# A change to a kernel

A Trainium2 kernel in raw Bass. Each change is traced through the code before it is run; then its result is given, and at the end why.

## The inputs

From the reference program:

~~~python
kernel_name = 'mk_flamingo_gated_d2_seqx_r8_daa9d4'
~~~

The reference program's inputs, by name, type and shape:

~~~text
x: float32 [16, 64, 256]
ctx_2048: float32 [16, 64, 256]
g_xattn: float32 [2]
g_ffn: float32 [2]
L0_xattn_ln_w: float32 [256]
L0_xattn_ln_b: float32 [256]
L0_xattn_wq: float32 [2048, 256]
L0_xattn_wq_scale: float32 []
L0_xattn_q_in_scale: float32 [256]
L0_xattn_wqx: float32 [2048, 256]
L0_xattn_wqx_scale: float32 []
L0_xattn_qx_in_scale: float32 [256]
L0_xattn_wk: float32 [1024, 256]
L0_xattn_wk_scale: float32 []
L0_xattn_k_in_scale: float32 [256]
L0_xattn_wv: float32 [1024, 256]
L0_xattn_wv_scale: float32 []
L0_xattn_v_in_scale: float32 [256]
L0_xattn_w_kv_x: float32 [2048, 256]
L0_xattn_qln_w: float32 [128]
L0_xattn_qln_b: float32 [128]
L0_xattn_kln_w: float32 [128]
L0_xattn_kln_b: float32 [128]
L0_xattn_qxln_w: float32 [128]
L0_xattn_qxln_b: float32 [128]
L0_xattn_kxln_w: float32 [128]
L0_xattn_kxln_b: float32 [128]
L0_xattn_wproj: float32 [256, 4096]
L0_xattn_proj_w_scale: float32 []
L0_xattn_proj_in_scale: float32 []
L0_xattn_proj_smooth: float32 [4096]
L0_ffn_router_w: float32 [32, 256]
L0_ffn_w_gate: float32 [32, 256, 96]
L0_ffn_w_up: float32 [32, 256, 96]
L0_ffn_w_down: float32 [32, 96, 256]
L1_xattn_gamma: float32 []
L1_ffn_gate_W_packed: int32 [2048, 128]
L1_ffn_gate_scales: float32 [2048, 8]
L1_ffn_up_W_packed: int32 [2048, 128]
L1_ffn_up_scales: float32 [2048, 8]
L1_ffn_down_W_packed: int32 [256, 1024]
L1_ffn_down_scales: float32 [256, 64]
~~~

## The kernel

This version passes the check below. Parts that the changes do not touch are left out, as marked.

~~~python
from contextlib import ExitStack
import numpy as np
import concourse.bass as bass
from concourse import mybir
ALU = mybir.AluOpType
ACT = mybir.ActivationFunctionType
AX = mybir.AxisListType
F32 = mybir.dt.float32
F32R = mybir.dt.float32r
BF16 = mybir.dt.bfloat16
U16 = mybir.dt.uint16
FP8 = mybir.dt.float8e4
I32 = mybir.dt.int32
P = 128
BATCH, SEQ, HID = 16, 64, 256
TOKENS = BATCH * SEQ
TILES = TOKENS // P
CH = HID // P
HEADS, GROUPS, HD = 16, 8, 128
HPG = HEADS // GROUPS
EPS = 1e-5
FP8_MAX = 448.0
V_LNW, V_LNB, V_IN, V_HLN, V_SMOOTH, V_SCALAR = 0, 2, 4, 12, 20, 52
S_WQ, S_WQX, S_WK, S_WV, S_PW, S_PI, S_GX0, S_GX1, S_GF0, S_GF1, S_GAMMA = range(V_SCALAR, V_SCALAR + 11)
# ... lines 25 to 30 stand in the diff
    for f in halves:
        for n in range(4 * f, 4 * f + 4):
            if ready is not None:
                dve.wait_ge(*ready(n))
# ... lines 35 to 38 left out
def row_rstd(nc, pool, mv, rstd, half_neg, stats_in, s0, chain, c0, halves=(0, 1)):
    for f in halves:
        cols = slice(4 * f, 4 * f + 4)
        pool.wait_ge(stats_in, s0 + 8 * f + 8)
        nc.gpsimd.tensor_scalar(rstd[:, cols], mv[:, cols, 1], 1.0, EPS, ALU.mult, ALU.add).then_inc(chain, 1)
        pool.wait_ge(chain, c0 + 2 * f + 1)
        nc.gpsimd.tensor_tensor(rstd[:, cols], rstd[:, cols], half_neg[:, cols], ALU.pow).then_inc(chain, 1)
def row_scale(nc, dve, x, h, mv, rstd, rstd_in, d0, done, halves=(0, 1)):
    for n in range(4 * halves[0], 4 * halves[-1] + 4):
        if n % 4 == 0:
            dve.wait_ge(rstd_in, d0 + 2 * (n // 4) + 2)
        nc.vector.tensor_scalar(h[:, n, :], x[:, n, :], mv[:, n, 0:1], rstd[:, n:n + 1],
                                ALU.subtract, ALU.mult).then_inc(done, 1)
def round_to_fp8(nc, chain, y, e, out):
    chain(nc.vector.tensor_scalar(y, y, -FP8_MAX, FP8_MAX, ALU.max, ALU.min))
    chain(nc.vector.tensor_scalar(e.bitcast(U16), y.bitcast(U16), 0x7F80, None, ALU.bitwise_and))
    chain(nc.vector.tensor_scalar(e, e, 2.0 ** -6, 24.0, ALU.max, ALU.mult))
    chain(nc.vector.tensor_tensor(y, y, e, ALU.add))
    chain(nc.vector.tensor_tensor(out, y, e, ALU.subtract))
def gated_attention(nc, k, a):
    x, ident, centre, vec, ps = k.x, k.ident, k.centre, k.vec, k.ps
    with ExitStack() as st:
        sb = lambda name, shape, dt: st.enter_context(nc.sbuf_tensor(name, shape, dt))
# ... lines 62 to 90 left out
        mx = sb("mx", [P, 2, 8], F32)
        total = sb("total", [P, 2, 8], F32)
        probs = sb("probs", [P, 2, 8, SEQ], F32)
# ... lines 94 to 98 left out
        names = ("x_in0", "x_in1", "c_in", "v_in", "ident_in", "centre_in", "stats_done", "row_std_done", "row_normed", "c_turned", "c_high",
# ... lines 100 to 102 left out
                 "tq_copied", "tk_copied", "scores_ready", "max_done", "shifted", "exp_done", "total_done",
# ... lines 104 to 122 left out
        def _(sp):
            def load_rows(g):
                if later(4 * g):
                    sp.wait_ge(s["wt_ready"], 4 * g)
                for j, name in enumerate(("wq", "wqx")):
                    src = a[name].rearrange("(g h d) i -> g d h i", h=HPG, d=HD)
                    sp.dma_start(w_rows[:, HPG * j:HPG * j + HPG, :], src[g]).then_inc(s["w_in"], 16)
                for j, (name, part) in enumerate((("wk", 0), ("w_kv_x", 0), ("w_kv_x", 1), ("wv", 0))):
                    src = a[name].rearrange("(r g d) i -> r g d i", g=GROUPS, d=HD)[part]
# ... lines 132 to 151 left out
        def _(pe):
            mm = nc.tensor.matmul
            def turn_weights(g, j, bank):
                if j == 0:
                    pe.wait_ge(s["w_in"], 96 * g + 96)
                c, half = divmod(j, 2)
                for b in range(4):
                    blk = 4 * half + b
                    last = mm(ps[:, bank, b * P:b * P + P], w_rows[:, blk, c * P:c * P + P],
# ... lines 161 to 170 left out
            def project(h, half, i, par):
                first, tokens = PROJ + 2 * (i % 2), slice((4 * half + i) * P, (4 * half + i) * P + P)
# ... lines 173 to 176 left out
                for bank, col, n, kind, wcol in ((0, 0, 256, 0, 0), (0, 256, 256, 1, 256), (1, 0, 128, 2, 512),
# ... lines 178 to 183 left out
                    for j, (c, left, w) in enumerate(steps):
                        last = mm(ps[:, first + bank, col:col + n], left[:, c, tokens], w[:, c, wcol:wcol + n],
# ... lines 186 to 195 left out
            def scores(u, half, r):
# ... lines 197 to 201 left out
                for b in range(8):
                    batch = 8 * half + b
                    last = mm(ps[:, S_BANK, b * SEQ:b * SEQ + SEQ], qT[:, r, batch].rearrange("p h s -> p (h s)"),
                              kT[:, r, batch * SEQ:batch * SEQ + SEQ], start=True, stop=True)
                last.then_inc(s["scores_ready"], 1)
            def turn_probs(u, half, r):
                pe.wait_ge(s["probs_ready"], 2 * u + r + 1)
                for pair in range(4):
                    last = nc.tensor.transpose(ps[:, PT_BANK, pair * P:pair * P + P],
                                               probs[:, r, 2 * pair:2 * pair + 2, :].rearrange("p b t -> p (b t)"), ident[:])
                last.then_inc(s["pt_ready"], 1)
            def values(u, half, r):
# ... lines 214 to 218 left out
                for j in range(2):
                    if r == 1:
                        pe.wait_ge(s["cat_taken0"], 2 * u + j + 1)
                    for q in range(2):
                        pair = 2 * j + q
                        col = (1 - r) * HD
# ... lines 225 to 329 left out
        def _(act):
            def weights_high(g, par, j, bank):
                c, half = divmod(j, 2)
                act.wait_ge(s["wt_ready"], 4 * g + j + 1)
                for col, n, scale in SCALED[half]:
                    dst = wt_hi[:, par, c, half * 512 + col:half * 512 + col + n]
# ... lines 336 to 372 left out
            def take(u, g):
# ... lines 374 to 378 left out
                for j in range(2):
                    act.wait_ge(s["pv_ready"], 4 * u + j + 3)
                    dst = y16[:, 1, :, j * 256:j * 256 + 256].rearrange("p h (b s) -> p b h s", b=4)
# ... lines 382 to 385 left out
            def exponent(u, r):
                act.wait_ge(s["shifted"], 2 * u + r + 1)
                nc.scalar.activation(probs[:, r], probs[:, r], ACT.Exp, scale=float(HD) ** -0.5).then_inc(s["exp_done"], 1)
            def probs_out(u, r):
# ... lines 390 to 392 left out
                for b in range(2):
                    rows = slice(64 * b, 64 * b + 64)
                    nc.scalar.copy(pT[rows, :, b, :], ps[rows, PT_BANK, :].rearrange("p (q m) -> p q m", q=4)
                                   ).then_inc(s["pt_copied"], 1)
            def step(g, par, half, attend=True, output=True, more=True):
                h = 2 * g + half
                u = h - 1
                def piece(n, bank):
# ... lines 401 to 459 left out
        def _(pool):
# ... lines 461 to 477 left out
            def normalise_probs(u, r):
                pool.wait_ge(s["rtotal_done"], 2 * u + r + 1)
                nc.gpsimd.tensor_tensor(probs[:, r], probs[:, r], total[:, r, :].unsqueeze(2).broadcast_to([P, 8, SEQ]),
                                        ALU.mult).then_inc(s["probs_ready"], 1)
# ... lines 482 to 496 left out
        def _(dve):
# ... lines 498 to 511 left out
            def weights_low(g, par, j, bank):
                c, half = divmod(j, 2)
                dve.wait_ge(s["wt_hi_done"], 4 * g + j + 1)
                for col, n, scale in SCALED[half]:
                    cols = slice(half * 512 + col, half * 512 + col + n)
                    dst, high, src = wt_lo[:, par, c, cols], wt_hi[:, par, c, cols].bitcast(F32), ps[:, bank, col:col + n]
# ... lines 518 to 523 left out
            def output_weights_low(g, j, bank):
                dve.wait_ge(s["wp_hi_done"], 2 * g + j + 1)
                nc.vector.tensor_tensor(wp_lo[:, HPG * j:HPG * j + HPG, :].rearrange("p h o -> p (h o)"), ps[:, bank, :],
                                        wp_hi[:, HPG * j:HPG * j + HPG, :].rearrange("p h o -> p (h o)").bitcast(F32),
                                        ALU.subtract).then_inc(s["wp_lo_done"], 1)
            def normalise(h, i):
# ... lines 530 to 534 left out
                nc.vector.tensor_tensor(qn[:, i % 2, 0:4, :], ps[:, bank, :].rearrange("p (h d) -> p h d", h=4),
                                        rstd[:, i % 2, 0:4].unsqueeze(2).broadcast_to([P, 4, HD]), ALU.mult)
                dve.wait_ge(s["v_copied"], n + 1)
                nc.vector.tensor_tensor(qn[:, i % 2, 4:6, :], ps[:, bank + 1, 0:256].rearrange("p (h d) -> p h d", h=2),
                                        rstd[:, i % 2, 4:6].unsqueeze(2).broadcast_to([P, 2, HD]), ALU.mult
                                        ).then_inc(s["normed"], 1)
            def queries(h, half, i):
                t = 4 * half + i
                dve.wait_ge(s["tq_ready"], 4 * h + i + 1)
                for r in range(2):
                    last = nc.vector.tensor_scalar(qT[:, r, 2 * t:2 * t + 2].rearrange("p b h s -> p h b s"),
                                                   ps[:, PROJ + 2 * (i % 2), 256 * r:256 * r + 256].rearrange("p (h b s) -> p h b s", h=HPG, b=2),
                                                   vec[:, V_HLN + 2 * r:V_HLN + 2 * r + 1],
                                                   vec[:, V_HLN + 2 * r + 1:V_HLN + 2 * r + 2], ALU.mult, ALU.add)
                last.then_inc(s["tq_copied"], 1)
            def shift(u, r):
                dve.wait_ge(s["scores_ready"], 2 * u + r + 1)
                scores = ps[:, S_BANK, :].rearrange("p (b t) -> p b t", b=8)
                nc.vector.tensor_reduce(mx[:, r, :], scores, AX.X, ALU.max).then_inc(s["max_done"], 1)
# ... lines 554 to 556 left out
                nc.vector.tensor_tensor(probs[:, r], scores, mx[:, r, :].unsqueeze(2).broadcast_to([P, 8, SEQ]),
                                        ALU.subtract).then_inc(s["shifted"], 1)
            def totals(u, r):
                dve.wait_ge(s["exp_done"], 2 * u + r + 1)
                nc.vector.tensor_reduce(total[:, r, :], probs[:, r], AX.X, ALU.add).then_inc(s["total_done"], 1)
                dve.wait_ge(s["total_done"], 2 * u + r + 1)
                nc.vector.reciprocal(total[:, r, :], total[:, r, :]).then_inc(s["rtotal_done"], 1)
            def take(u, g):
                if later(2 * u - 1):
                    dve.wait_ge(s["catq_ready"], 2 * u - 1)
                for j in range(2):
                    dve.wait_ge(s["pv_ready"], 4 * u + j + 1)
                    dst = y16[:, 0, :, j * 256:j * 256 + 256].rearrange("p h (b s) -> p b h s", b=4)
                    src = ps[:, CAT_BANK + j, :].rearrange("p (b h s) -> p b h s", b=4, h=HPG)
                    for h in range(HPG):
                        factor = r_smooth[:, 0, HPG * g + h:HPG * g + h + 1] if isinstance(g, int) else r_smooth[:, 0, bass.ds(HPG * g + h, 1)]
                        last = nc.vector.tensor_scalar(dst[:, :, h, :], src[:, :, h, :], factor, None, ALU.mult)
# ... lines 574 to 587 left out
            def add_outputs(v, half):
                for j in range(2):
                    dve.wait_ge(s["out_ready"], 2 * v + j + 1)
                    rows = acc[:, 4 * half + 2 * j:4 * half + 2 * j + 2, :].rearrange("p t o -> p (t o)")
                    nc.vector.tensor_tensor(rows, rows, ps[:, CAT_BANK + j, :], ALU.add).then_inc(s["out_added"], 1)
            def step(g, par, half, attend=True, output=True, more=True):
                h = 2 * g + half
                u, ug = h - 1, (g if half else g - 1)
                def piece(n, bank):
# ... lines 597 to 618 left out
                piece(0, PT_BANK)
# ... lines 620 to 622 left out
                piece(1, S_BANK)
# ... lines 624 to 627 left out
                piece(2, S_BANK)
            row_stats(nc, dve, x, stats, mv, s["stats_done"], 0, ready=lambda n: (s[f"x_in{n // 4}"], 16))
            dve.wait_ge(s["v_in"], 16)
            nc.vector.reciprocal(r_in[:], vec[:, V_IN:V_IN + 8]).then_inc(s["params_ready"], 1)
            nc.vector.reciprocal(r_smooth[:], vec[:, V_SMOOTH:V_SMOOTH + 2 * HEADS].rearrange("p (a h) -> p a h", a=2)
                                 ).then_inc(s["params_ready"], 1)
            for t in range(4):
                nc.vector.tensor_scalar(w_scale[:, CH * t:CH * t + CH], vec[:, V_IN + CH * t:V_IN + CH * t + CH],
                                        vec[:, S_WQ + t:S_WQ + t + 1], None, ALU.mult).then_inc(s["params_ready"], 1)
            row_scale(nc, dve, x, h_rows, mv, row_std, s["row_std_done"], 1, s["row_normed"])
            row_stats(nc, dve, h_rows, stats, mv, s["stats_done"], 2 * TILES, ready=lambda n: (s["row_normed"], n + 1))
            for j in range(2 * CH):
                half, c = divmod(j, CH)
                cols = slice(half * 512, half * 512 + 512)
                dve.wait_ge(s["c_high"], j + 1)
                nc.vector.tensor_tensor(ctx_lo[:, c, cols], ps[:, j, :], ctx_hi[:, c, cols].bitcast(F32), ALU.subtract
# ... lines 644 to 665 left out
            nc.vector.tensor_scalar(mx[:, 0, 0:1], vec[:, S_PW:S_PW + 1], vec[:, S_PI:S_PI + 1], k.gain[:, 0:1],
                                    ALU.mult, ALU.mult).then_inc(s["fin_step"], 1)
            dve.wait_ge(s["fin_step"], 1)
            dve.wait_ge(s["out_added"], 4 * GROUPS)
            nc.vector.scalar_tensor_tensor(x[:].rearrange("p t o -> p (t o)"), acc[:].rearrange("p t o -> p (t o)"),
                                           mx[:, 0, 0:1], x[:].rearrange("p t o -> p (t o)"), ALU.mult, ALU.add)
class TurnedNorm:
    def __init__(self, nc, k, st, name, interleaved):
        sb = lambda n, shape, dt: st.enter_context(nc.sbuf_tensor(name + n, shape, dt))
# ... lines 675 to 688 left out
    def vector_low(self, dve):
        nc, k = self.nc, self.k
        for j in range(2 * CH):
            half, c = divmod(j, CH)
            cols = slice(half * 512, half * 512 + 512)
            dve.wait_ge(self.high, j + 1)
            nc.vector.tensor_tensor(k.hT_lo[:, c, cols], k.ps[:, j, :], k.hT_hi[:, c, cols].bitcast(F32), ALU.subtract
                                    ).then_inc(self.low, 1)
    def tensor(self, pe):
        nc, k = self.nc, self.k
        for j in range(2 * CH):
            half, c = divmod(j, CH)
            pe.wait_ge(self.normed, 4 * half + 4)
            for t in range(4):
                rows = self.h[:, half * 4 + t, :]
                src = rows.rearrange("p (j c) -> p c j", c=CH)[:, c, :] if self.interleaved else rows[:, c * P:c * P + P]
                last = nc.tensor.transpose(k.ps[:, j, t * P:t * P + P], src, k.ident[:])
            last.then_inc(self.turned, 1)
    def scalar(self, act):
        nc, k = self.nc, self.k
        for j in range(2 * CH):
            half, c = divmod(j, CH)
            act.wait_ge(self.turned, j + 1)
            nc.scalar.copy(k.hT_hi[:, c, half * 512:half * 512 + 512], k.ps[:, j, :]).then_inc(self.high, 1)
# ... lines 713 to 718 stand in the diff
        self.nc, self.k, self.a = nc, k, a
        self.rows = sb("rows", [P, TILES, HID], F32)
        self.hi = sb("hi", [P, TILES, HID], F32R)
        self.lo = sb("lo", [P, TILES, HID], F32R)
        self.spread_in = sb("spread_in", [P, 16, P], F32)
        self.minus_in = sb("minus_in", [P, 2, P], F32)
# ... lines 725 to 731 stand in the diff
        a = self.a
        sp.dma_start(self.rows[:], a["ctx"].rearrange("b s d -> (b s) d").rearrange("(n p) d -> p n d", p=P)).then_inc(self.rows_in, 16)
        sp.dma_start(self.spread_in[:], a["spread"]).then_inc(self.spread_arrived, 16)
        sp.dma_start(self.minus_in[:], a["minus"]).then_inc(self.minus_arrived, 16)
    def scalar(self, act):
        act.wait_ge(self.rows_in, 16)
        self.nc.scalar.copy(self.hi[:], self.rows[:]).then_inc(self.high, 1)
# ... lines 739 to 743 left out
    def vector(self, dve):
        dve.wait_ge(self.high, 1)
        self.nc.vector.tensor_tensor(self.lo[:], self.rows[:], self.hi[:].bitcast(F32), ALU.subtract)
    def gpsimd(self, pool):
        nc = self.nc
        nc.gpsimd.memset(self.vmask[:], 0.0).then_inc(self.zeroed, 1)
        nc.gpsimd.memset(self.mx[:], 0.0)
# ... lines 751 to 757 stand in the diff
        sb = lambda n, shape, dt: st.enter_context(nc.sbuf_tensor("route_" + n, shape, dt))
        self.nc, self.k, self.a = nc, k, a
        E = EXPERTS
# ... lines 761 to 764 left out
        self.probs = sb("probs", [P, TILES, E], F32)
        self.rest = sb("rest", [P, TILES, E], F32)
        self.parts = sb("parts", [P, TILES, 3, E], BF16)
        self.col = sb("col", [P, TILES], F32)
        self.top = sb("top", [P, TILES, 8], F32)
        (self.r_in, self.split, self.logits_ready, self.shifted, self.exp_done, self.chain_step, self.parts_ready, self.rw_turned,
         self.rw_copied) = [st.enter_context(nc.semaphore("route_" + n)) for n in (
             "r_in", "split", "logits_ready", "shifted", "exp_done", "chain_step", "parts_ready", "rw_turned", "rw_copied")]
    def sync(self, sp):
        sp.dma_start(self.r_rows[:], self.a["router"]).then_inc(self.r_in, 16)
    def tensor_logits(self, pe):
        nc, k, E = self.nc, self.k, EXPERTS
        pe.wait_ge(self.split, 2)
        for n in range(TILES):
            steps = [(c, l, w) for c in range(CH) for l, w in ((k.hT_hi, self.r_hi), (k.hT_hi, self.r_lo), (k.hT_lo, self.r_hi))]
            for j, (c, left, w) in enumerate(steps):
# ... lines 781 to 790 left out
    def scalar_exponent(self, act):
        act.wait_ge(self.shifted, 1)
        self.nc.scalar.activation(self.probs[:], self.probs[:], ACT.Exp).then_inc(self.exp_done, 1)
# ... lines 794 to 796 left out
    def vector_split(self, dve):
# ... lines 798 to 802 left out
        nc.vector.tensor_tensor(self.r_lo[:], self.r_rows[:], self.r_hi[:].bitcast(F32), ALU.subtract).then_inc(self.split, 1)
    def vector_choose(self, dve):
        nc, probs, rest, top, col, parts, step = self.nc, self.probs, self.rest, self.top, self.col, self.parts, self.chain_step
# ... lines 806 to 813 left out
        chain(nc.vector.tensor_reduce(col[:], logits, AX.X, ALU.max))
        nc.vector.tensor_tensor(probs[:], logits, over(col[:]), ALU.subtract).then_inc(self.shifted, 1)
        dve.wait_ge(self.exp_done, 1)
        chain(nc.vector.tensor_reduce(col[:], probs[:], AX.X, ALU.add))
        chain(nc.vector.reciprocal(col[:], col[:]))
        chain(nc.vector.tensor_tensor(probs[:], probs[:], over(col[:]), ALU.mult))
        for n in range(TILES):
            ins = nc.vector.max(top[:, n, :], probs[:, n, :])
# ... lines 822 to 824 left out
        for n in range(TILES):
            nc.vector.match_replace(rest[:, n, :], top[:, n, :], probs[:, n, :], 0.0).then_inc(step, 1)
            n_step[0] += 1
        dve.wait_ge(step, n_step[0])
        chain(nc.vector.tensor_tensor(probs[:], probs[:], rest[:], ALU.subtract))
        chain(nc.vector.tensor_reduce(col[:], top[:], AX.X, ALU.add))
        chain(nc.vector.reciprocal(col[:], col[:]))
        chain(nc.vector.tensor_tensor(probs[:], probs[:], over(col[:]), ALU.mult))
        chain(nc.vector.tensor_copy(parts[:, :, 0, :], probs[:]))
        chain(nc.vector.tensor_tensor(probs[:], probs[:], parts[:, :, 0, :], ALU.subtract))
        chain(nc.vector.tensor_copy(parts[:, :, 1, :], probs[:]))
        chain(nc.vector.tensor_tensor(probs[:], probs[:], parts[:, :, 1, :], ALU.subtract))
        nc.vector.tensor_copy(parts[:, :, 2, :], probs[:]).then_inc(self.parts_ready, 1)
class FourBitWeights:
    WALL = 6 * 2 * P
    def __init__(self, nc, k, a, st):
        sb = lambda n, shape, dt: st.enter_context(nc.sbuf_tensor("ffn_" + n, shape, dt))
        self.nc, self.a = nc, a
        self.w_all = sb("w_all", [P, 2, self.WALL], F32)
        self.w_hi = sb("w_hi", [P, 2, self.WALL], F32R)
        self.w_lo = sb("w_lo", [P, 2, self.WALL], F32R)
# ... lines 846 to 851 left out
        self.s = {n: st.enter_context(nc.semaphore("ffn_" + n))
                  for n in ("w_in0", "w_in1", "unpack", "w_ready", "w_hi_done", "w_lo_done")}
# ... lines 854 to 859 left out
    def unpack(self, dve, j, b, part, free):
# ... lines 861 to 865 left out
        if part == 0:
            self.arrived(dve, j, b)
            if free:
                dve.wait_ge(s["w_lo_done"], 2 * j + b - 1)
# ... lines 870 to 876 left out
        for nibble in range(2):
            last = nc.vector.scalar_tensor_tensor(
                self.w_all[:, b, :].rearrange("p (a c n) -> p a c n", a=3, c=2)[:, :, nibble, :],
                self.values[:].bitcast(FP8).rearrange("p a (n c) -> p a c n", c=2)[:, :, nibble, :], 64.0,
                self.w_scales[:, b], ALU.mult, ALU.mult)
# ... lines 882 to 888 left out
        self.turn.vector_rows(dve, halves=(0,))
    def scalar_ahead(self, act):
        act.wait_ge(self.s["w_ready"], 1)
        self.nc.scalar.copy(self.w_hi[:, 0, :], self.w_all[:, 0, :]).then_inc(self.s["w_hi_done"], 1)
# ... lines 893 to 900 stand in the diff
    WG, WD = NBLK * P, NBLK * HID
    WALL = 2 * CH * WG + WD
    ps, x, ident = k.ps, k.x, k.ident
    func = ACT.Silu if moe else ACT.Gelu_apprx_tanh
    G_BANK, U_BANK, R_BANK, OUT = 0, 1, 2, 4
    with ExitStack() as st:
        sb = lambda n, shape, dt: st.enter_context(nc.sbuf_tensor(name + n, shape, dt))
        sem = lambda n: st.enter_context(nc.semaphore(name + n))
        if moe:
            w_all = sb("w_all", [P, 2, WALL], F32)
            w_hi = sb("w_hi", [P, 2, WALL], F32R)
            w_lo = sb("w_lo", [P, 2, WALL], F32R)
            pick = sb("pick", [3 * EXPERTS, 2, NBLK * P], BF16)
        else:
            w_all, w_hi, w_lo = k.ffn.w_all, k.ffn.w_hi, k.ffn.w_lo
# ... lines 916 to 925 left out
        s.update({n: sem(n) for n in ("w_in0", "w_in1", "w_hi_done", "w_lo_done")} if moe else k.ffn.s)
# ... lines 927 to 929 left out
        def _(sp):
            def load(j, b, free):
                if free:
                    sp.wait_ge(s["w_lo_done" if moe else "w_ready"], 2 * j + b - 1)
                if moe:
                    sp.dma_start(w_all[:, b, :], a["experts"][2 * j + b]).then_inc(s[f"w_in{b}"], 16)
# ... lines 936 to 952 left out
                    sp.dma_start(out_rows[:, 2 * q:2 * q + 2, :], x[:, 2 * q:2 * q + 2, :]).then_inc(s["stored"], 16)
                sp.wait_ge(s["stored"], 16 * (TILES // 2))
        @block.gpsimd
        def _(pool):
# ... lines 957 to 964 stand in the diff
                low(0, 1, False)
                k.context.gpsimd(pool)
            else:
                turn.gpsimd(pool, halves=(1,))
# ... lines 969 to 973 left out
        def _(pe):
            mm = nc.tensor.matmul
            turn.tensor(pe)
            pe.wait_ge(s["zeroed"], 1)
            for o in range(2 * CH):
                mm(ps[:, OUT + o, :], zero[:, 0:P], zero[:], start=True, stop=False, skip_group_check=True)
            def half_block(j, b, blk, half, first=False):
                v = 2 * NBLK * (2 * j + b) + 2 * blk + half
                tokens = slice(half * 512, half * 512 + 512)
                if blk == 0 and half == 0:
                    pe.wait_ge(s["w_lo_done"], 2 * j + b + 1)
                for sem_free, sem_ready, bank, base in (("act_done", "g_ready", G_BANK, 0), (used, "u_ready", U_BANK, CH * WG)):
                    if not first:
                        pe.wait_ge(s[sem_free], v)
                    steps = [(c, w, h) for c in range(CH) for w, h in ((w_hi, k.hT_hi), (w_lo, k.hT_hi), (w_hi, k.hT_lo))]
                    for n, (c, w, h) in enumerate(steps):
                        col = base + c * WG + blk * P
                        last = mm(ps[:, bank, :], w[:, b, col:col + P], h[:, c, tokens], start=(n == 0), stop=(n == len(steps) - 1))
                    last.then_inc(s[sem_ready], 1)
                if moe:
# ... lines 994 to 1000 left out
                    mm(ps[:, R_BANK, :], pick[:, b, blk * P:blk * P + P], k.rwT[:, tokens], start=True, stop=True
                       ).then_inc(s["r_ready"], 1)
            def down(j, b, blk, half):
                v = 2 * NBLK * (2 * j + b) + 2 * blk + half
                pe.wait_ge(s["in_lo_done"], v + 1)
                for o in range(CH):
                    for w, h in ((w_hi, in_hi), (w_lo, in_hi), (w_hi, in_lo)):
                        col = 2 * CH * WG + blk * HID + o * P
                        last = mm(ps[:, OUT + 2 * o + half, :], w[:, b, col:col + P], h[:, half, :],
# ... lines 1010 to 1028 left out
            for j in range(2 * CH):
                half, o = divmod(j, CH)
# ... lines 1031 to 1038 left out
        def _(act):
            def high(j, b, free):
# ... lines 1041 to 1046 left out
                nc.scalar.copy(w_hi[:, b, :], w_all[:, b, :]).then_inc(s["w_hi_done"], 1)
# ... lines 1048 to 1088 left out
            for j in range(2 * CH):
                half, o = divmod(j, CH)
# ... lines 1091 to 1094 left out
        def _(dve):
            def unit(j, b, blk, half, first):
# ... lines 1097 to 1101 left out
                if moe:
                    nc.vector.tensor_tensor(act_g[:, half, :], act_g[:, half, :], ps[:, U_BANK, :], ALU.mult).then_inc(s["gated"], 1)
                    dve.wait_ge(s["gated"], v + 1)
                    dve.wait_ge(s["r_ready"], v + 1)
                    nc.vector.tensor_tensor(inner[:, half, :], act_g[:, half, :], ps[:, R_BANK, :], ALU.mult).then_inc(s["inner_done"], 1)
                else:
                    nc.vector.tensor_tensor(inner[:, half, :], act_g[:, half, :], ps[:, U_BANK, :], ALU.mult).then_inc(s["inner_done"], 1)
                dve.wait_ge(s["in_hi_done"], v + 1)
                nc.vector.tensor_tensor(in_lo[:, half, :], inner[:, half, :], in_hi[:, half, :].bitcast(F32), ALU.subtract
# ... lines 1111 to 1137 left out
            for q in range(TILES // 2):
                dve.wait_ge(s["turned"], q + 1)
                rows = x[:, 2 * q:2 * q + 2, :].rearrange("p t o -> p (t o)")
                nc.vector.scalar_tensor_tensor(rows, ps[:, q, :], k.gain[:, gain:gain + 1], rows, ALU.mult, ALU.add
                                               ).then_inc(s["x_updated"], 1)
def mixture_of_experts(nc, k, a):
    k.context_stack = ExitStack()
    k.context = Context(nc, k, a, k.context_stack)
    with ExitStack() as st:
        sb = lambda n, shape, dt: st.enter_context(nc.sbuf_tensor("moe_" + n, shape, dt))
# ... lines 1148 to 1150 left out
        gated_mlp(nc, k, a, "moe_", moe=True, gain=2)
def nvfp4_mlp(nc, k, a):
    with ExitStack() as st:
        sb = lambda n, shape, dt: st.enter_context(nc.sbuf_tensor("ffn_" + n, shape, dt))
        k.hT_hi = sb("hT_hi", [P, CH, TOKENS], F32R)
        k.hT_lo = sb("hT_lo", [P, CH, TOKENS], F32R)
        gated_mlp(nc, k, a, "ffn_", moe=False, gain=3)
    k.late_stack.close()
    k.context_stack.close()
def channel_attention(nc, k, a):
    x, ident, vec, ps = k.x, k.ident, k.vec, k.ps
    k.late_stack = ExitStack()
    k.ffn = FourBitWeights(nc, k, a, k.late_stack)
    with ExitStack() as st:
        sb = lambda n, shape, dt: st.enter_context(nc.sbuf_tensor("ca_" + n, shape, dt))
# ... lines 1166 to 1169 left out
        gain = sb("gain", [P, 1], F32)
# ... lines 1171 to 1174 left out
        c_rows, c_hi, c_lo = k.context.rows, k.context.hi, k.context.lo
        spread, minus, mx, vmask = k.context.spread, k.context.minus, k.context.mx, k.context.vmask
        qk_rows = sb("qk_rows", [P, 2, 2, 2, HID], F32R)
        mT = sb("mT", [P, HID], F32R)
        probs = sb("probs", [P, 4, 512], F32)
        inv = sb("inv", [P, HID], F32)
        part = sb("part", [P, HID], F32)
        s = {n: sem(n) for n in ("stats_done", "rstd_step", "row_normed", "c_turned", "c_copied", "h_high", "rest_high", "h_low", "gain_ready",
                                 "rep_ready", "rep_copied", "a_ready", "a_reduced", "mt_ready", "mt_copied", "b_ready",
                                 "exp_done", "pv_done", "values_set", "inverted", "weighed", "out_taken")}
        A_BANK, B_BANK, REP_BANK, MT_BANK = 0, 2, 5, 6
        OUT_BANK = (4, 7)
# ... lines 1187 to 1193 stand in the diff
            k.ffn.load(sp, 0, 0)
            k.ffn.load(sp, 0, 1)
        @block.tensor
        def _(pe):
            mm = nc.tensor.matmul
            def replicate(i, par, group, first=False):
                if not first:
                    pe.wait_ge(s["rep_copied"], 2 * (2 * i + par) + group)
                for which, (hi, lo) in enumerate(((h_hi, h_lo), (c_hi, c_lo))):
                    for part_of, src in enumerate((hi, lo)):
                        last = mm(ps[:, REP_BANK, which * HID:which * HID + HID],
                                  spread[:, ((par * 2 + group) * 2 + which) * 2 + part_of, :], src[:, i, :],
                                  start=(part_of == 0), stop=(part_of == 1))
                last.then_inc(s["rep_ready"], 1)
            def row_scores(i, par, pair, first=False):
                b = 2 * i + par
                if pair % 2 == 0:
                    pe.wait_ge(s["rep_copied"], 2 * b + pair // 2 + 1)
# ... lines 1212 to 1218 stand in the diff
                last.then_inc(s["a_ready"], 1)
            def turn_maxima(i, par, first=False):
                b = 2 * i + par
# ... lines 1222 to 1224 left out
                for qt in range(CH):
                    last = nc.tensor.transpose(ps[:, MT_BANK, qt * P:qt * P + P], mx[:, qt, :], ident[:])
                last.then_inc(s["mt_ready"], 1)
            def column_scores(i, par, pair, first=False):
                n = C_HEADS * (2 * i + par) + 2 * pair
                if pair == 0:
                    pe.wait_ge(s["mt_copied"], 2 * i + par + 1)
# ... lines 1232 to 1259 stand in the diff
                    if scores_after:
                        row_scores(ni, npar, pair)
                    column_scores(i, par, pair, first)
                    if pair == 0 and scores_after:
                        replicate(ni, npar, 1)
                    if pair == 2 and rows_after:
# ... lines 1266 to 1268 left out
                    if pair >= 1:
                        weigh(i, par, pair - 1, first)
                if scores_after:
                    turn_maxima(ni, npar)
                weigh(i, par, C_HEADS // 2 - 1, first)
            for j in range(2 * CH):
                half, c = divmod(j, CH)
# ... lines 1276 to 1282 left out
            for pair in range(4):
                row_scores(0, 0, pair, first=(pair == 0))
                if pair == 0:
# ... lines 1286 to 1295 left out
        def _(act):
            def take_rows(i, par, group):
                act.wait_ge(s["rep_ready"], 2 * (2 * i + par) + group + 1)
                nc.scalar.copy(qk_rows[:, par, group].rearrange("p w n -> p (w n)"), ps[:, REP_BANK, :]).then_inc(s["rep_copied"], 1)
            def batch(i, par, first=False, scores_after=True, rows_after=True):
                ni, npar = (i, 1) if par == 0 else (i + 1, 0)
                for head in range(C_HEADS):
                    n = C_HEADS * (2 * i + par) + head
                    act.wait_ge(s["b_ready"], n + 1)
                    if not (first and head < 4):
                        act.wait_ge(s["pv_done"], n - 3)
                    nc.scalar.activation(probs[:, head % 4, :], ps[:, B_BANK + head % 2, :], ACT.Exp,
                                         scale=float(C_DIM) ** -0.5).then_inc(s["exp_done"], 1)
                    if head == 1 and scores_after:
                        take_rows(ni, npar, 1)
                    if head == 5 and rows_after:
                        take_rows(i + 1, par, 0)
            for j in range(2 * CH):
                half, c = divmod(j, CH)
# ... lines 1315 to 1318 left out
            for par, group in ((0, 0), (0, 1), (1, 0)):
                take_rows(0, par, group)
# ... lines 1321 to 1328 left out
        @block.gpsimd
        def _(pool):
            def values(i, par, first=False):
                if not first:
# ... lines 1333 to 1339 stand in the diff
            row_rstd(nc, pool, mv, rstd, k.half_neg, s["stats_done"], 0, s["rstd_step"], 0)
            pool.wait_ge(s["row_normed"], TILES)
            nc.gpsimd.tensor_copy(h_hi[:, 1:TILES], h[:, 1:TILES]).then_inc(s["rest_high"], 1)
            pool.wait_ge(s["c_copied"], 2 * CH)
# ... lines 1344 to 1349 left out
        @block.vector
        def _(dve):
            def maxima(i, par, pair):
                b = 2 * i + par
# ... lines 1354 to 1361 stand in the diff
                dve.wait_ge(s["mt_ready"], 2 * i + par + 1)
# ... lines 1363 to 1374 stand in the diff
                ni, npar = (i, 1) if par == 0 else (i + 1, 0)
                if scores_after:
                    maxima(ni, npar, 0)
                    if first:
                        dve.wait_ge(s["rest_high"], 1)
                        nc.vector.tensor_tensor(h_lo[:, 1:TILES], h[:, 1:TILES], h_hi[:, 1:TILES].bitcast(F32), ALU.subtract
# ... lines 1381 to 1389 left out
            nc.vector.tensor_scalar(gain[:], vec[:, S_GAMMA:S_GAMMA + 1], k.gain[:, 1:2], None, ALU.mult).then_inc(s["gain_ready"], 1)
            row_scale(nc, dve, x, h, mv, rstd, s["rstd_step"], 0, s["row_normed"])
            dve.wait_ge(s["h_high"], 1)
            nc.vector.tensor_tensor(h_lo[:, 0], h[:, 0], h_hi[:, 0].bitcast(F32), ALU.subtract).then_inc(s["h_low"], 1)
            dve.wait_ge(s["gain_ready"], 1)
            for pair in range(4):
                maxima(0, 0, pair)
# ... lines 1397 to 1407 left out
def build(nc, a, out, stages):
    k = Core()
    k.out = out
    with ExitStack() as ctx:
        sb = lambda name, shape, dt: ctx.enter_context(nc.sbuf_tensor(name, shape, dt))
# ... lines 1413 to 1416 left out
        k.gain = sb("gain", [P, 4], F32)
        k.eps = sb("eps", [P, 8], F32)
        k.half_neg = sb("half_neg", [P, 8], F32)
        k.ps = ctx.enter_context(nc.psum_tensor("ps", [P, 8, 512], F32))
        for stage in stages:
            stage(nc, k, a)
def pack_vectors(v):
    col = lambda n: np.ascontiguousarray(np.asarray(v[n]).reshape(-1, P).T)
    row = lambda n, i=0: np.broadcast_to(np.asarray(v[n]).reshape(-1)[i], (P, 1))
    parts = [col(n) for n in ("L0_xattn_ln_w", "L0_xattn_ln_b", "L0_xattn_q_in_scale", "L0_xattn_qx_in_scale",
# ... lines 1427 to 1434 left out
def lay_out(inputs):
# ... lines 1436 to 1440 left out
                        ("w_kv_x", "L0_xattn_w_kv_x"), ("wproj", "L0_xattn_wproj")):
        arrays[short] = v[name]
    row = np.arange(P)
    head, product, channel = row // C_ROWS, row // C_DIM % C_PARTS, row % C_DIM
# ... lines 1445 to 1451 stand in the diff
    minus = np.zeros((P, 2, P), np.float32)
    for group in range(2):
        minus[group::C_ROWS, group, :] = -1.0
    arrays["minus"] = minus
# ... lines 1456 to 1460 left out
    rows = np.arange(EXPERTS * EXPERT_ROWS) // EXPERT_ROWS
    pick = np.tile(rows[None, :] == np.arange(EXPERTS)[:, None], (3, 1)).astype(mybir.dt.np(BF16))
# ... lines 1463 to 1481 left out
~~~

## The check

Each version is built for the chip and then run in the instruction-level simulator with its race detector on. The run must end, and the outputs must be finite and agree with the reference within bounds. A version can fail by a data race, a semaphore race, a deadlock, NaN or inf, wrong values, a read of memory that it has not written, or a refusal by the build. The simulator fills memory that was never written with NaN and refuses most reads of bytes that still belong to an earlier tile.

## Change 1, to the kernel above

~~~diff
--- before.py
+++ after.py
@@ -25,6 +25,7 @@
 N_VEC = V_SCALAR + 11
 EXPERTS, EXPERT_ROWS = 32, 96
 STEPS = 8
+LOW_PIECE = 384
 class Core:
     pass
 def row_stats(nc, dve, x, stats, mv, stats_out, s0, ready=None, halves=(0, 1)):
@@ -713,6 +714,7 @@
 C_HEADS, C_DIM, C_PARTS = 8, 8, 4
 C_ROWS = C_DIM * C_PARTS
 C_GROUP = P // C_ROWS
+PAIRS = ((0, 4), (1, 5), (6, 2), (7, 3))
 class Context:
     def __init__(self, nc, k, a, st):
         sb = lambda n, shape, dt: st.enter_context(nc.sbuf_tensor("context_" + n, shape, dt))
@@ -725,7 +727,7 @@
         self.spread = sb("spread", [P, 16, P], F32R)
         self.minus = sb("minus", [P, 2, P], F32R)
         self.mx = sb("mx", [P, CH, P], F32)
-        self.vmask = sb("vmask", [P, 2, CH, C_HEADS, P], F32)
+        self.vmask = sb("vmask", [P, 2, CH, C_HEADS, 2 * C_ROWS], F32)
         self.rows_in, self.spread_arrived, self.minus_arrived, self.high, self.zeroed = [
             st.enter_context(nc.semaphore("context_" + n)) for n in ("rows_in", "spread_arrived", "minus_arrived", "high", "zeroed")]
     def sync(self, sp):
@@ -751,7 +753,7 @@
         pool.wait_ge(self.zeroed, 1)
         for par in range(2):
             for head in range(C_HEADS):
-                col = (1 - par) * 64 + head * C_DIM
+                col = C_ROWS + head % C_GROUP * C_DIM
                 nc.gpsimd.memset(self.vmask[:, par, :, head, col:col + C_DIM], 1.0)
 class Router:
     def __init__(self, nc, k, a, st):
@@ -893,8 +895,11 @@
     def gpsimd_ahead(self, pool):
         self.turn.gpsimd(pool, halves=(0,))
         pool.wait_ge(self.s["w_hi_done"], 1)
-        self.nc.gpsimd.tensor_tensor(self.w_lo[:, 0, :], self.w_all[:, 0, :], self.w_hi[:, 0, :].bitcast(F32), ALU.subtract
-                                     ).then_inc(self.s["w_lo_done"], 1)
+        for piece in range(0, self.WALL, LOW_PIECE):
+            cols = slice(piece, piece + LOW_PIECE)
+            last = self.nc.gpsimd.tensor_tensor(self.w_lo[:, 0, cols], self.w_all[:, 0, cols], self.w_hi[:, 0, cols].bitcast(F32),
+                                                ALU.subtract)
+        last.then_inc(self.s["w_lo_done"], 1)
 def gated_mlp(nc, k, a, name, moe, gain):
     NBLK = 3 if moe else 2
     STEPS = 8
@@ -957,8 +962,10 @@
             nc.gpsimd.memset(zero[:], 0.0).then_inc(s["zeroed"], 1)
             def low(j, b, free):
                 pool.wait_ge(s["w_hi_done"], 2 * j + b + 1)
-                nc.gpsimd.tensor_tensor(w_lo[:, b, :], w_all[:, b, :], w_hi[:, b, :].bitcast(F32), ALU.subtract
-                                        ).then_inc(s["w_lo_done"], 1)
+                for piece in range(0, WALL, LOW_PIECE):
+                    cols = slice(piece, piece + LOW_PIECE)
+                    last = nc.gpsimd.tensor_tensor(w_lo[:, b, cols], w_all[:, b, cols], w_hi[:, b, cols].bitcast(F32), ALU.subtract)
+                last.then_inc(s["w_lo_done"], 1)
             if moe:
                 turn.gpsimd(pool)
                 low(0, 0, False)
@@ -1187,7 +1194,7 @@
         block = st.enter_context(nc.Block())
         LAST = BATCH // 2 - 1
         def cut(head):
-            group, j = divmod(head, C_GROUP)
+            group, j = head // C_GROUP, (head + 2 * (head // C_GROUP)) % C_GROUP
             return group, slice(C_ROWS * j, C_ROWS * j + C_ROWS)
         @block.sync
         def _(sp):
@@ -1212,7 +1219,7 @@
                 if not first:
                     pe.wait_ge(s["a_reduced"], 4 * b + pair)
                 for e in range(2):
-                    group, rows = cut(2 * pair + e)
+                    group, rows = cut(PAIRS[pair][e])
                     for qt in range(CH):
                         last = mm(ps[:, A_BANK + e, qt * HID:qt * HID + HID], qk_rows[rows, par, group, 0, qt * P:qt * P + P],
                                   qk_rows[rows, par, group, 1, :], start=True, stop=True)
@@ -1232,28 +1239,30 @@
                 if not (first and par == 0 and pair == 0):
                     pe.wait_ge(s["exp_done"], n)
                 for e in range(2):
-                    group, rows = cut(2 * pair + e)
+                    group, rows = cut(PAIRS[pair][e])
                     mm(ps[:, B_BANK + e, :].rearrange("p (c n) -> p c n", c=CH), minus[rows, group, :],
                        mT[rows, :].unsqueeze(1).broadcast_to([C_ROWS, CH, HID]), start=True, stop=False)
                 for c in range(CH):
                     for e in range(2):
-                        group, rows = cut(2 * pair + e)
+                        group, rows = cut(PAIRS[pair][e])
                         last = mm(ps[:, B_BANK + e, c * HID:c * HID + HID], qk_rows[rows, par, group, 1, c * P:c * P + P],
                                   qk_rows[rows, par, group, 0, :], start=False, stop=(c == CH - 1))
                         if c == CH - 1:
                             last.then_inc(s["b_ready"], 1)
             def weigh(i, par, pair, first=False):
-                for head in (2 * pair, 2 * pair + 1):
-                    n = C_HEADS * (2 * i + par) + head
-                    pe.wait_ge(s["exp_done"], n + 1)
-                    if head == 0:
-                        pe.wait_ge(s["values_set"], 2 * i + par + 1)
-                        if not first:
-                            pe.wait_ge(s["out_taken"], 2 * i + par - 1)
-                    for c in range(CH):
-                        last = mm(ps[:, OUT_BANK[par], 0:HID], vmask[:, par, c, head, :], probs[:, head % 4, c * HID:c * HID + HID],
-                                  start=(head == 0 and c == 0), stop=(head == C_HEADS - 1 and c == CH - 1))
-                    last.then_inc(s["pv_done"], 1)
+                pe.wait_ge(s["exp_done"], C_HEADS * (2 * i + par) + 2 * pair + 2)
+                if pair == 0:
+                    pe.wait_ge(s["values_set"], 2 * i + par + 1)
+                    if not first:
+                        pe.wait_ge(s["out_taken"], 2 * i + par - 1)
+                for c in range(CH):
+                    for e, head in enumerate(PAIRS[pair]):
+                        half = 64 * (head // C_GROUP)
+                        last = mm(ps[half:half + 64, OUT_BANK[par], 0:HID], vmask[:, par, c, head, :],
+                                  probs[:, (2 * pair + e) % 4, c * HID:c * HID + HID],
+                                  start=(pair == 0 and c == 0), stop=(pair == C_HEADS // 2 - 1 and c == CH - 1))
+                        if c == CH - 1:
+                            last.then_inc(s["pv_done"], 1)
             def batch(i, par, first=False, scores_after=True, rows_after=True):
                 ni, npar = (i, 1) if par == 0 else (i + 1, 0)
                 for pair in range(C_HEADS // 2):
@@ -1333,7 +1342,7 @@
                     pool.wait_ge(s["pv_done"], C_HEADS * (2 * i + par - 1))
                 flat = vmask[:, par].rearrange("p c h m -> p c (h m)")
                 for head in range(C_HEADS):
-                    col = head * P + par * 64 + head * C_DIM
+                    col = head * 2 * C_ROWS + head % C_GROUP * C_DIM
                     src = cT[:].rearrange("p c (n b m) -> p c n b m", b=2, m=64)[:, :, i, par, head * C_DIM:head * C_DIM + C_DIM]
                     last = nc.gpsimd.tensor_copy(flat[:, :, col:col + C_DIM], src)
                 last.then_inc(s["values_set"], 1)
@@ -1354,8 +1363,8 @@
                 dve.wait_ge(s["a_ready"], 4 * b + pair + 1)
                 if pair == 0 and not (isinstance(i, int) and i == 0 and par == 0):
                     dve.wait_ge(s["mt_ready"], b)
-                group, j = divmod(2 * pair, C_GROUP)
-                dst = mx[:].rearrange("p q (j r) -> p j q r", j=C_GROUP)[:, j:j + 2, :, group]
+                at, to = [rows.start + group for group, rows in (cut(head) for head in PAIRS[pair])]
+                dst = mx[:, :, at:to + 1:to - at].rearrange("p q e -> p e q")
                 nc.vector.tensor_reduce(dst, ps[:, A_BANK:A_BANK + 2, :].rearrange("p e (q l) -> p e q l", q=CH), AX.X, ALU.max
                                         ).then_inc(s["a_reduced"], 1)
             def take_maxima(i, par):
@@ -1363,12 +1372,18 @@
                 nc.vector.tensor_copy(mT[:], ps[:, MT_BANK, 0:HID]).then_inc(s["mt_copied"], 1)
             def finish(i, par):
                 b = 2 * i + par
-                mine, sums = (slice(64 * par, 64 * par + 64), slice(64 - 64 * par, 128 - 64 * par))
+                mine = slice(64 * par, 64 * par + 64)
                 dve.wait_ge(s["pv_done"], C_HEADS * (b + 1))
-                nc.vector.reciprocal(inv[mine, :], ps[sums, OUT_BANK[par], 0:HID]).then_inc(s["inverted"], 1)
+                for half in range(2):
+                    sums = slice(64 * half + C_ROWS, 64 * half + 64)
+                    last = nc.vector.reciprocal(inv[64 * half:64 * half + C_ROWS, :], ps[sums, OUT_BANK[par], 0:HID])
+                last.then_inc(s["inverted"], 1)
                 dve.wait_ge(s["inverted"], b + 1)
-                nc.vector.scalar_tensor_tensor(part[mine, :], ps[mine, OUT_BANK[par], 0:HID], gain[mine, 0:1], inv[mine, :],
-                                               ALU.mult, ALU.mult).then_inc(s["out_taken"], 1)
+                for half in range(2):
+                    rows, to = slice(64 * half, 64 * half + C_ROWS), slice(64 * par + C_ROWS * half, 64 * par + C_ROWS * half + C_ROWS)
+                    last = nc.vector.scalar_tensor_tensor(part[to, :], ps[rows, OUT_BANK[par], 0:HID], gain[rows, 0:1], inv[rows, :],
+                                                          ALU.mult, ALU.mult)
+                last.then_inc(s["out_taken"], 1)
                 dve.wait_ge(s["out_taken"], b + 1)
                 nc.vector.tensor_tensor(x[mine, i, :], x[mine, i, :], part[mine, :], ALU.add).then_inc(s["weighed"], 1)
             def batch(i, par, first=False, scores_after=True):
@@ -1445,7 +1460,7 @@
     spread = np.zeros((P, 2, 2, 2, 2, P), np.float32)
     for parity in range(2):
         for group in range(2):
-            source = 64 * parity + (group * C_GROUP + head) * C_DIM + channel
+            source = 64 * parity + (group * C_GROUP + (head + 2 * group) % C_GROUP) * C_DIM + channel
             for which, low in enumerate((product % 2, product // 2)):
                 spread[source, parity, group, which, low, row] = 1.0
     arrays["spread"] = spread.reshape(P, 16, P)
~~~

### Trace

1. The diff, hunk by hunk.
- `LOW_PIECE = 384` is added.
- `PAIRS = ((0, 4), (1, 5), (6, 2), (7, 3))` is added.
- `vmask` shrinks to `[P, 2, CH, 8, 64]`.
- The ones columns of `vmask` become `32 + head % 4 * 8`.
- `gpsimd_ahead` and `low` split the `w_lo` subtraction into pieces, with one `w_lo_done` increment on the last.
- `cut` rotates the strip of group 1.
- `row_scores` and `column_scores` take heads from `PAIRS[pair]`, which changes the `group` index into `qk_rows`.
- `weigh` writes half-height outputs in `OUT_BANK[par]` and waits on `exp_done` once per pair.
- `values` gets new columns.
- `maxima` writes two stepped columns of `mx`.
- `finish` splits the reciprocal and the scaling by half.
- `spread` permutes the sources of group 1.

2. Pieces of `w_lo`. In the four-bit path WALL is 6·2·128 = 1536, so the pieces start at 0, 384, 768 and 1152. In the MoE path WG = 384 and WD = 768, so WALL = 4·384 + 768 = 2304, six pieces. Both divide evenly. The pieces are disjoint and none reads another's output, and each core keeps its own 16 partitions. Each core does its pieces in turn, so the last completion follows the earlier shares. This closes.

3. `vmask` columns. Ones for head 0 lie at 32..39 and for head 7 at 56..63. Values for head 7 begin at flat 7·64 + 24 = 472, local 24..31. Values fill 0..31 and ones 32..63, all within 64, and the full memset covers the rest. Space falls from 16 KiB to 8 KiB per partition.

4. `cut` against `spread`. Heads 0..3 give group 0, j = 0..3. Heads 4, 5, 6, 7 give group 1, j = 2, 3, 0, 1. In `spread`, group 1 strip 0 sources (4 + 2)·8, head 6; strip 2 sources (4 + 0)·8, head 4. They agree.

5. `maxima`. Pair 0: at = 0, to = 64 + 1 = 65, slice 0:66:65 gives columns 0 and 65. Pair 1 gives 32 and 97. Pair 2: head 6 is 0 + 1 = 1, head 2 is 64, slice 1:65:63 gives 1 and 64. Pair 3 gives 33 and 96. The steps are positive, and `[P, 2, 2]` matches the reduce. `minus[group::32, group, :] = -1` selects exactly row 32j + group after the transpose. This closes.

6. `weigh`. Could the two halves of one bank clear each other's bits? The outputs are partitions 0:64 and 64:128, different quadrants. The Trainium skill's PSUM page says `first_mm` clears per bank and written quadrant, so each half starts its own group safely. Both use full-K operands, so no different row tiles share the bank. The `probs` slot `(2 * pair + e) % 4` matches the order in which ACT counts positions. For pair 3 of batch 0 the wait is `exp_done` ≥ 8, the eighth exponential. This closes.

7. `finish`. Reciprocals read 32:64 and 96:128 and write `inv` 0:32 and 64:96. The scaling reads PSUM, `gain` and `inv` on those same rows and writes `part` at 64·par + 32·half, the token's channel order. The `inverted` wait precedes it, and `x[mine]` follows `out_taken`. Operands start on quadrant boundaries. This closes.

8. `row_scores`: who has written the `qk_rows` group that each pair reads? The unchanged wait is `if pair % 2 == 0: pe.wait_ge(s["rep_copied"], 2 * b + pair // 2 + 1)`. Pair 0 therefore waits for 2b + 1. The writer is `take_rows(i, par, group)`, which copies `qk_rows[:, par, group]` and raises `rep_copied` to 2b + group + 1. So 2b + 1 means group 0 is copied, and group 1 needs 2b + 2. Previously pairs 0 and 1 were heads 0..3, all group 0. Now pair 0 is heads 0 and 4, and head 4 reads `qk_rows[64:96, par, 1, ...]`.

9. Could issue order cover this in the steady loop? In `batch`, `row_scores(ni, npar, pair)` comes first, then `column_scores`, and only then `if pair == 0 and scores_after: replicate(ni, npar, 1)`. For batch(0, 0), (ni, npar) = (0, 1), b = 1. Row scores pair 0 waits for `rep_copied` ≥ 3. The copies made beforehand are (0,0), (0,1) and (1,0), three in all, so the wait passes. It then reads par 1 group 1, whose source matmuls are issued later in the same PE stream. ACT writes that region under `if head == 1 and scores_after: take_rows(ni, npar, 1)`. No increment of that copy precedes the read; the value read is always from before the copy. In a middle trip, b = 7, the wait is for 15 and the bytes are those of batch 5, same parity.

10. Is the access a race or merely ordered stale data? In the first batch the copy follows the read through `rep_ready`: the PE increment comes after the read in program order, with in-order matmuls. That WAR may thus be ordered, leaving stale or unwritten data. The prologue is different. `row_scores(0, 0, 0)` waits for `rep_copied` ≥ 1 while `take_rows(0, 0, 1)` raises it to 2. Lines 1276 to 1282 and 1286 to 1295, which place the prologue's replicates, are left out. If `replicate(0, 0, 1)` precedes the loop, the ACT copy and this read run unordered; if it follows, the read precedes the write by order.

11. `column_scores`, pair 3, against the early refill of group 0. Pair 3 is now heads 7 and 3, and head 3 reads `qk_rows[96:128, par, 0]`. At `pair == 2 and rows_after` the PE does what lines 1266 to 1268 hold, and ACT performs `take_rows(i + 1, par, 0)` after head position 5. That copy needs `rep_ready`, which the PE must raise near there to feed it. Pair 3's scores wait for `exp_done` ≥ n = 6 in batch 0; the exponential of position 5 supplies it, before the copy is issued. The copy of `qk_rows[:, 0, 0]` and the PE read of `qk_rows[96:128, 0, 0]` then run together. No wait on `rep_copied` stands before the read, and nothing on ACT waits for pair 3. Formerly pair 3 was heads 6 and 7, group 1, so the refill of group 0 was harmless. This is an unordered pair of accesses, repeated in every batch with `rows_after`.

12. Weighing. The dependencies of `qk_rows` were counted for pairs that each stay in one group, and the new pairs mix groups. Step 11 gives a definite race between ACT and PE, and step 8 gives a probable one in the prologue plus stale row maxima. Unwritten bytes or NaN in the first read of group 1 are possible, but earlier stages used much of SBUF and the addresses are not known. Wrong maxima might even cancel in part in a softmax. The race detector is the likeliest first report, with a read of unwritten memory as the rival.

Verdict before the run: it fails with a data race (chance of passing: 4 in 100).

### Result

The version read memory that it had not written, or went out of bounds.

~~~text
RuntimeError: Attempt to read data for sbuf tensor ca_qk_rows (id: 103) accessed memory that's potentially conflicting with
  - moe_outT (line 912, 
~~~

## Trying a fix

Steps 8 and 9: `ca_qk_rows` (id 103) is read before group 1 is copied; line 912 belongs to `moe_outT`, the earlier owner, and the message is cut there. Row scores and `maxima` can pair heads within a group; step 11's refill must follow pair 3.

~~~diff
--- before.py
+++ after.py
@@ -1220,5 +1220,5 @@
                     pe.wait_ge(s["a_reduced"], 4 * b + pair)
                 for e in range(2):
-                    group, rows = cut(PAIRS[pair][e])
+                    group, rows = cut(2 * pair + e)
                     for qt in range(CH):
                         last = mm(ps[:, A_BANK + e, qt * HID:qt * HID + HID], qk_rows[rows, par, group, 0, qt * P:qt * P + P],
@@ -1272,5 +1272,5 @@
                     if pair == 0 and scores_after:
                         replicate(ni, npar, 1)
-                    if pair == 2 and rows_after:
+                    if pair == 3 and rows_after:
                         if first:
                             pe.wait_ge(s["h_low"], 2)
@@ -1318,5 +1318,5 @@
                     if head == 1 and scores_after:
                         take_rows(ni, npar, 1)
-                    if head == 5 and rows_after:
+                    if head == 7 and rows_after:
                         take_rows(i + 1, par, 0)
             for j in range(2 * CH):
@@ -1364,5 +1364,5 @@
                 if pair == 0 and not (isinstance(i, int) and i == 0 and par == 0):
                     dve.wait_ge(s["mt_ready"], b)
-                at, to = [rows.start + group for group, rows in (cut(head) for head in PAIRS[pair])]
+                at, to = [rows.start + group for group, rows in (cut(head) for head in (2 * pair, 2 * pair + 1))]
                 dst = mx[:, :, at:to + 1:to - at].rearrange("p q e -> p e q")
                 nc.vector.tensor_reduce(dst, ps[:, A_BANK:A_BANK + 2, :].rearrange("p e (q l) -> p e q l", q=CH), AX.X, ALU.max
~~~

Row pairs 0 and 1 read only group 0 and pairs 2 and 3 only group 1, as `rep_copied` assumes; the `mx` columns become 0/32, 64/96, 65/97 and 1/33. The refill now follows the last column scores through `rep_ready`, and counts keep their order. Exponentials 6 and 7 need nothing from it, so no deadlock is expected. Left-out lines under the moved branch likely replicate group 0. A hidden fault in the half-height weighing remains possible. Chance of passing: 87 in 100.

The patched version passed the check.

The pass confirms that the repaired order satisfies the check; the patched version was not run on a chip. It cures the fault: row scores again match `rep_copied`, and column scores and weighing keep `PAIRS`. It gives up cross-group pairs in `row_scores` and the refill's overlap with pair 3. Moving the refill rests on a guess at lines 1266 to 1268, and no run tested that hunk alone.

## Why change 1 failed

The rule comes from the check's own text: most reads of bytes that still belong to an earlier tile are refused. A counted wait does not cover a copy that comes after those that it counts. Before the change, row pairs 0 and 1 used group 0 and pairs 2 and 3 group 1, which is how `pair // 2 + 1` counts.

In `batch`, by the code's own order, pair 0 on a chip would compute head 4's row maxima from leftover bytes for the first parity 1 batch and from batch b − 2 in later trips (not run). The message names neither the group nor the pair. The prologue's read of group 1 for parity 0 stands earlier in the PE stream and may be the one refused; its order against the copy depends on left-out lines.

The trace in hindsight. Steps 8 and 9 reached the cause; step 12 ranked it wrongly. Step 9 had shown that "the value read is always from before the copy". For the first parity 1 batch there is no earlier copy, so this is an unwritten read on every schedule. Step 12 called this place "stale row maxima" and set it below step 11, saying "the addresses are not known". No address was needed: the check refuses most reads of bytes of an earlier tile and fills never-written ones with NaN, and `qk_rows` had no writer there. The trace also passed over row pair 1: its head 5 reads group 1 after `replicate(ni, npar, 1)` has been issued, with no wait on `rep_copied`, so that read and ACT's copy are unordered. The patch removes this too, since row pair 1 reads only group 0 again.

Step 11 named a second fault: ACT's refill of group 0 against pair 3's head 3. It comes in pair 2 or later of a batch, after the bad read of pair 0, so it could not be met first. It rests on an inferred place for the refill's `replicate`, and no run showed it. The patched version keeps head 3 in pair 3 and moves both ends of the refill behind that pair's column scores.

To carry over. When heads are re-paired across separately copied groups, recompute every counted wait for each group a pair now reads, and every refill for the last pair that reads it. On the first trip, where the only producer is ordered after the read, forecast an unwritten read before a race.
